# A change to a kernel

A Trainium2 kernel in raw Bass. Each change is traced through the code before it is run; then its result is given, and at the end why.

## The inputs

From the reference program:

~~~python
kernel_name = 'mk_adj_ffn_d1_adj_r2_02df37'
~~~

The reference program's inputs, by name, type and shape:

~~~text
x: float32 [128, 128, 256]
adj: float32 [128, 128, 128]
L0_gnn_Wv: float32 [256, 256]
L0_gnn_bv: float32 [256]
L0_gnn_aw: float32 [512, 1]
L0_gnn_ab: float32 [1]
L0_gnn_Wk: float32 [3, 256, 256]
L0_gnn_bk: float32 [3, 256]
L0_ffn_switch_w: float32 [16, 256]
L0_ffn_switch_b: float32 [16]
L0_ffn_expert_w: float32 [16, 256, 256]
L0_ffn_expert_b: float32 [16, 256]
~~~

## The kernel

This version passes the check below. Parts that the changes do not touch are left out, as marked.

~~~python
from contextlib import ExitStack
import concourse.bass as bass
from concourse import mybir
P = 128
ALU = mybir.AluOpType
ACT = mybir.ActivationFunctionType
F32 = mybir.dt.float32
F32R = mybir.dt.float32r
BF16 = mybir.dt.bfloat16
U32 = mybir.dt.uint32
I32 = mybir.dt.int32
AX_X = mybir.AxisListType.X
# ... lines 13 to 16 left out
BODY = 16
G = 4
FILL_AT = 1
NOWHERE = 1.0e6
LAG_X1 = 2
# ... lines 22 to 30 left out
def graph_then_experts(nc, x, adj, WvT, bv, aw, ab, Wk, bk, swT, sb_, ewT, eb, out):
    B, N, D = x.shape
    KT = D // P
    E = swT.shape[1]
    TOK = B * N
# ... lines 36 to 40 left out
    ROW = D + 4
# ... lines 42 to 44 left out
    PASSES = B // BODY
    RB, RI, RY = 4, 8, 8
    EPP = 2
    NB = BODY // G
    NG = B // G
    WOVEN = B + 1 - FIRST_STEP * G - LAG_TILE
# ... lines 51 to 53 left out
    assert N == P and Wk.shape[0] == 3 and B % BODY == 0 and G == 4
    rowbuf = nc.dram_tensor("rowbuf", [ROWS, ROW], F32, kind="Internal").ap()
    parts = nc.dram_tensor("parts", [2, E, D], F32R, kind="Internal").ap()
    with ExitStack() as ctx:
        def sb(name, shape, dt=F32):
            return ctx.enter_context(nc.sbuf_tensor(name, shape, dt))
        def psum(name):
            return ctx.enter_context(nc.psum_tensor(name, [P, 512], F32))
        def sem(name):
            return ctx.enter_context(nc.semaphore(name))
        ps_z0 = [psum("ps_z0a"), psum("ps_z0b")]
# ... lines 65 to 69 left out
        ps_log, ps_tile = ps_lg
        ps_bx = [*ps_z12, ps_tile]
        ps_by = ps_z0
        ident = sb("ident", [P, P])
        onesf = sb("onesf", [P, P])
        steps_bf = sb("steps_bf", [P, P], BF16)
        before_bf = sb("before_bf", [P, P], BF16)
        two_ones = sb("two_ones", [P, P], F32R)
        rev = sb("rev", [P, G, E])
        swb = sb("swb", [P, E])
        sw = sb("sw", [P, KT, E])
# ... lines 81 to 85 left out
        abt = sb("abt", [P, 1])
        cvec = sb("cvec", [P, NV])
        csum = sb("csum", [P, 2])
        cjs = sb("cjs", [P, 2])
        w12r = lent[:, 0:4, :].rearrange("p (t k) d -> p t (k d)", t=KT)
        w12h = sb("w12h", [P, KT, 2 * D], F32R)
        w12l = sb("w12l", [P, KT, 2 * D], F32R)
        lent_w = sb("lent_w", [P, KT * W0C])
        w0r = lent_w[:].rearrange("p (t d) -> p t d", t=KT)
# ... lines 95 to 104 stand in the diff
        ebp = sb("ebp", [P, E * D], F32R)
        ewr = sb("ewr", [P, EPP, KT, D])
        ewh = sb("ewh", [P, E, KT, D], F32R)
        ewl = sb("ewl", [P, E, KT, D], F32R)
        xin = sb("xin", [P, BODY, D])
        ain = sb("ain", [P, BODY, N])
        rows = sb("rows", [P, BODY, ROW])
        rin = sb("rin", [P, RI, ROW])
        od = sb("od", [P, 2 * G, D])
# ... lines 114 to 130 left out
        tt = sb("tt", [P, 2, N])
        z2 = sb("z2", [P, 2, D])
        z1 = sb("z1", [P, 2, D])
        st2 = sb("st2", [P, 2, 6])
        mv2 = sb("mv2", [P, 2 * G, 2])
# ... lines 136 to 170 left out
        past = lent_w[:, 0:LASTS * E].rearrange("p (t e) -> p t e", e=E)
        pick = lent_b[:, 0:LASTS * E].rearrange("p (t e) -> p t e", e=E)
        most = sb("most", [P, E])
        kept = sb("kept", [P, E + 1])
        fall = sb("fall", [P, E])
        base = sb("base", [P, LASTS])
        stop = sb("stop", [P, LASTS])
        over = sb("over", [P, LASTS])
        mask = sb("mask", [P, LASTS])
# ... lines 180 to 186 stand in the diff
        s_ebz = sem("s_ebz")
        d_ew = [sem(f"d_ew{q}") for q in range(EPP)]
        d_x = [sem(f"d_x{q}") for q in range(NB)]
        d_a = [sem(f"d_a{q}") for q in range(NB)]
        d_fill = sem("d_fill")
        d_scat = [sem(f"d_scat{q}") for q in range(NB)]
        d_out = [sem(f"d_out{q}") for q in range(2)]
        s_fill = sem("s_fill")
        s_passed = sem("s_passed")
        s_pc = sem("s_pc")
        s_vc = sem("s_vc")
# ... lines 198 to 221 left out
        s_tz1 = sem("s_tz1")
        s_x1 = sem("s_x1")
        s_st2 = sem("s_st2")
        s_mv2 = sem("s_mv2")
        s_ve2 = sem("s_ve2")
        s_r2 = sem("s_r2")
        s_sws = sem("s_sws")
# ... lines 229 to 242 left out
        s_odw = sem("s_odw")
# ... lines 244 to 266 left out
        def valid(it, rel):
            return not isinstance(it, int) or 0 <= it * BODY + rel < B
        def ge(eng, s, value):
            if not isinstance(value, int) or value > 0:
                eng.wait_ge(s, value)
        def alone(eng):
            eng.sem_inc(s_passed, 1)
# ... lines 274 to 281 left out
        def woven(it, k):
            i = it * BODY + k - FIRST_STEP * G - LAG_TILE
            return i if 0 <= i < WOVEN else None
        def tailed(it, k):
            i = it * BODY + k - (B + 1 + REST) + WOVEN
# ... lines 287 to 300 left out
        def _(sp):
# ... lines 302 to 304 left out
            def load(c, q):
                sp.dma_start(xin[:, q * G:(q + 1) * G, :], xd[c]).then_inc(d_x[q], 16)
                sp.dma_start(ain[:, q * G:(q + 1) * G, :], ad[c]).then_inc(d_a[q], 16)
            def load_expert(e):
                if e >= EPP:
                    sp.wait_ge(s_ewl, (e - EPP + 1) * KT)
                sp.dma_start(ewr[:, e % EPP], ewT[e].rearrange("(t p) f -> p t f", p=P)).then_inc(d_ew[e % EPP], 16)
            sp.dma_start(xin[:, 0:G, :], xd[0]).then_inc(d_x[0], 16)
            sp.dma_start(wvt, WvT.rearrange("(t p) d -> p t d", p=P)).then_inc(d_v, 16)
# ... lines 314 to 321 stand in the diff
                sp.dma_start(w12r[:, kt, D:2 * D], Wk[1, ks, :]).then_inc(d_w, 16)
                sp.dma_start(w0r[:, kt, 0:D], Wk[0, ks, :]).then_inc(d_w, 16)
            sp.dma_start(xin[:, G:2 * G, :], xd[1]).then_inc(d_x[1], 16)
            sp.dma_start(ain[:, 0:G, :], ad[0]).then_inc(d_a[0], 16)
            sp.dma_start(swb[:], sb_.rearrange("(a o) -> a o", a=1).to_broadcast([P, E])).then_inc(d_w, 16)
# ... lines 327 to 334 stand in the diff
                load(q, q)
            load_expert(1)
            sp.wait_ge(s_eb, 2)
            sp.dma_start(parts[0].bitcast(F32), ebh[:].bitcast(F32)).then_inc(d_ebp, 16)
            sp.dma_start(parts[1].bitcast(F32), ebl[:].bitcast(F32)).then_inc(d_ebp, 16)
            sp.wait_ge(d_ebp, 32)
            sp.wait_ge(s_ebz, 1)
            sp.dma_start(ebp[0:2, :].bitcast(F32), parts.rearrange("r e d -> r (e d)").bitcast(F32)).then_inc(d_ebp, 16)
            def store(c):
                sp.wait_ge(s_odw, (c + 1) * G)
                par = c % 2
                sp.dma_start(outd[c], od[:, par * G:(par + 1) * G, :]).then_inc(d_out[par], 16)
            def load_tile(i):
                if i >= RI:
                    sp.wait_ge(b_fin, i - RI + 1)
                first = sp.value_load(tab_row[0:1, i:i + 1], min_val=0, max_val=TOP)
                sp.dma_start(rin[:, i % RI, :], rowbuf[bass.ds(first, P, E), :]).then_inc(d_row[i % RI], 16)
            def load_step(c):
                sp.wait_ge(d_scat[c % NB], 16 * G * (c // NB + 1))
                if c == FIRST_STEP:
                    sp.wait_ge(d_fill, 16)
                if c >= FIRST_STEP:
                    sp.wait_ge(s_tab, c - FIRST_STEP + 1)
                    for i in range((c - FIRST_STEP) * G, (c - FIRST_STEP + 1) * G):
                        load_tile(i)
            for c in range(NG + 3):
# ... lines 361 to 366 left out
                if c + NB < NG:
                    sp.wait_ge(s_x1, (c + 1) * G)
# ... lines 369 to 373 left out
            sp.wait_ge(s_tab, NG - FIRST_STEP + 1)
            for i in range(STEPPED, NT):
                load_tile(i)
            for par in range(2):
                sp.wait_ge(d_out[par], 16 * (B // G // 2))
            for r in range(RY):
                sp.wait_ge(b_sc[r], 16 * len(range(r, NT, RY)))
        @block.gpsimd
        def _(pool):
            pool.memset(fill, 0.0).then_inc(s_pc, 1)
            pool.wait_ge(s_pc, 1)
            pool.memset(rin[:, RI - 1, TOKEN:ROW], NOWHERE).then_inc(s_fill, 1)
            pool.memset(onesf[:], 1.0).then_inc(s_pc, 1)
            pool.memset(steps_bf[:], float(E)).then_inc(s_pc, 1)
            pool.memset(mhalf[:], -0.5).then_inc(s_pc, 1)
# ... lines 389 to 396 stand in the diff
            pool.affine_select(before_bf[:], steps_bf[:], pattern=[[1, P]], compare_op=ALU.is_gt, fill=0.0,
                               base=0, channel_multiplier=-1).then_inc(s_pc, 1)
            pool.iota(rev[:], pattern=[[0, G], [-1, E]], base=E, channel_multiplier=0,
                      allow_small_or_imprecise_dtypes=True).then_inc(s_pc, 1)
            pool.iota(pos[:, 1, G * E:(G + 1) * E], pattern=[[1, E]], base=0, channel_multiplier=0,
                      allow_small_or_imprecise_dtypes=True).then_inc(s_pc, 1)
            pool.iota(rows[:, 0:G, TOKEN], pattern=[[P, G]], base=0, channel_multiplier=1,
                      allow_small_or_imprecise_dtypes=True).then_inc(s_tok, 1)
            def slot_fn(it, k):
                g = k + LEAD_X0
                if valid(it, g):
                    q = g // G % 2
                    if g % G == 0:
                        pool.wait_ge(s_ve1, bat(it, g) + 1)
                        pool.tensor_tensor(r1[:, q, :], ve1[:, q, :], mhalf[:], ALU.pow).then_inc(s_r1, 1)
                        pool.wait_ge(s_r1, bat(it, g) + 1)
                    ge(pool, s_x0t, it * BODY + g - 1)
                    alone(pool)
                    pool.tensor_scalar(x0[:, g % 2, :], xin[:, g % BODY, :], nm1[:, q, g % G:g % G + 1],
                                       r1[:, q, g % G:g % G + 1], ALU.add, ALU.mult).then_inc(s_x0, 1)
                i = woven(it, k - 1)
                if i is not None:
                    scatter(i)
                g = k - LAG_X1 - G
                if g % G == 0 and valid(it, g):
                    r = g % BODY
                    pool.wait_ge(s_ve2, bat(it, g) + 1)
                    pool.tensor_tensor(rows[:, r:r + G, RSTD], ve2[:, g // G % 2, :], mhalf[:],
                                       ALU.pow).then_inc(s_r2, 1)
                g = k - LAG_OUT
                if valid(it, g):
                    r = g % BODY
                    b2 = g // G % 2
                    i = b2 * G + g % G
                    if it * BODY + g == 0:
                        pool.wait_ge(d_fill, 16)
                        alone(pool)
                    if g % G == 0:
                        pool.wait_ge(s_slot, bat(it, g) + 1)
                        if not (isinstance(it, int) and it == 0 and g == 0):
                            pool.wait_ge(s_tok, bat(it, g))
                            alone(pool)
                            rp = (r - G) % BODY
                            pool.tensor_scalar(rows[:, r:r + G, TOKEN], rows[:, rp:rp + G, TOKEN],
                                               float(G * P), None, ALU.add).then_inc(s_tok, 1)
                        pool.wait_ge(s_tok, bat(it, g) + 1)
                        alone(pool)
                    pool.indirect_dma_start(
                        out=rowbuf, out_offset=bass.IndirectOffsetOnAxis(ap=idx[:, i:i + 1], axis=0),
                        in_=rows[:, r, :], in_offset=None, bounds_check=last_row, oob_is_err=False,
                    ).then_inc(d_scat[r // G], 16)
                if it * BODY + k > B:
                    i = tailed(it, k)
                    if i is not None and i > WOVEN:
# ... lines 451 to 472 left out
            pool.memset(ones_e[:], 1.0).then_inc(s_tk, 1)
            pool.memset(full[:], 0).then_inc(s_tk, 1)
            pool.memset(start[:], 0.0).then_inc(s_tk, 1)
            pool.memset(kept[:], 0.0).then_inc(s_tk, 1)
            pool.memset(step_u[:], 0.0).then_inc(s_tk, 1)
            pool.wait_ge(s_tk, 9)
            pool.iota(step_u[:, :, E - 1], pattern=[[TILE_U, LASTS]], base=TILE_U, channel_multiplier=0,
                      allow_small_or_imprecise_dtypes=True).then_inc(s_tk, 1)
# ... lines 481 to 494 stand in the diff
                gx = k - LAG_XFT
                if it == 0 and k == FILL_AT:
                    act.dma_start(rowbuf[0:E * P].rearrange("(p o) r -> p o r", o=E),
                                  fill.rearrange("p (o r) -> p o r", o=1).to_broadcast([P, E, ROW])).then_inc(d_fill, 16)
                if valid(it, g):
                    act.wait_ge(s_x0t, it * BODY + g + 1)
                    act.copy(xth[:, g % 2, :], ps_xt[:, 0:D]).then_inc(s_x0h, 1)
                if valid(it, gx):
# ... lines 503 to 505 left out
                if valid(it, g):
                    act.wait_ge(s_tt, it * BODY + g + 1)
                    act.copy(tt[:, g % 2, :], ps_t[:, P:2 * P]).then_inc(s_tte, 1)
                go = k - LAG_OUT
                if valid(it, go):
                    b2 = go // G % 2
                    j = go % G
                    if j == 0:
                        act.wait_ge(s_slot, bat(it, go) + 1)
                        ge(act, d_out[b2], 16 * 2 * it + 16 * ((go // G - b2) // 2))
                    act.activation(od[:, b2 * G + j, :], rows[:, go % BODY, 0:D], ACT.Identity,
                                   bias=oc[:, b2, j:j + 1], scale=oa[:, b2, j:j + 1]).then_inc(s_odw, 1)
                if valid(it, g):
                    act.wait_ge(s_tz2, it * BODY + g + 1)
                    act.copy(z1[:, g % 2, :], ps_z12[g % 2][:, D:2 * D]).then_inc(s_z1, 1)
                i = woven(it, k)
                if i is not None:
                    high(i)
                g = k
                if valid(it, g):
                    act.wait_ge(s_st, it * BODY + g + 1)
                    ge(act, s_em, it * BODY + g - 1)
                    act.activation(e1[:, g % 2, :], ps_t[:, 0:P], ACT.Exp, bias=svs[:, g % 2, 1:2])
                    act.activation(e2[:, g % 2, :], ps_t[:, 0:P], ACT.Exp, bias=svs[:, g % 2, 2:3],
# ... lines 530 to 532 left out
                g = k - LAG_X1 - G + 1
                if g % G == 0 and valid(it, g):
                    q = g // G % 2
                    act.wait_ge(s_mv2, it * BODY + g + G)
                    act.mul(nm2[:, q, :], mv2[:, q * G:(q + 1) * G, 0], -1.0)
                    act.add(ve2[:, q, :], mv2[:, q * G:(q + 1) * G, 1], EPS).then_inc(s_ve2, 1)
                g = k + LEAD_STATS - G
                if g % G == 0 and valid(it, g):
# ... lines 541 to 543 left out
                    act.add(ve1[:, q, :], mv1[:, q * G:(q + 1) * G, 1], EPS).then_inc(s_ve1, 1)
# ... lines 545 to 549 left out
                if m is not None:
                    act.wait_ge(d_ew[m // KT % EPP], 16 * (m // KT // EPP + 1))
                    act.copy(piece(ewh_f, m), staged(m)).then_inc(s_ewh, 1)
                i = woven(it, k + 1)
                if i is not None:
                    norm(i)
                if it * BODY + k == B + 1:
                    for i in range(3):
                        norm(WOVEN + i)
                if it * BODY + k == B + REST:
# ... lines 560 to 562 left out
                if i is not None:
                    tile(i)
            def norm(i):
                act.wait_ge(d_row[i % RI], 16 * (i // RI + 1))
                ge(act, b_xt, before_in(i) + 1)
                if i == WOVEN:
                    act.wait_ge(s_x0t, B)
                act.activation(x0[:, xr(i), :], rin[:, i % RI, 0:D], ACT.Identity, bias=rin[:, i % RI, NMR:NMR + 1],
# ... lines 571 to 579 left out
                    norm(i + 3)
            phase_a(act, slot_fn, -LEAD_STATS, LAG_OUT)
            for i in range(WOVEN + LAG_OUT - REST - 1, NT):
                tile(i)
        @block.vector
        def _(dve):
            vc = [0]
            def link(ins):
                vc[0] += 1
# ... lines 589 to 599 stand in the diff
                for kt in range(KT):
                    dve.tensor_copy(w0r[:, kt, D:D + 2], ps_set[:, 2 * kt:2 * kt + 2])
                link(dve.tensor_copy(cjs[:], ps_set[:, 2 * KT:2 * KT + 2]))
                link(dve.tensor_scalar(w0r[:, :, D + 2], w0r[:, :, D + 1], SLOPE, None, ALU.mult))
                link(dve.tensor_copy(w0h[:], w0r))
                link(dve.tensor_tensor(w0l[:], w0r, w0h[:].bitcast(F32), ALU.subtract))
                link(dve.tensor_tensor(csum[:, 0:1], cjs[:, 0:1], cjs[:, 1:2], ALU.add))
                link(dve.tensor_tensor(cvec[:, 1:2], csum[:, 0:1], abt[:], ALU.add))
                link(dve.tensor_scalar(cvec[:, 2:3], cvec[:, 1:2], SLOPE, None, ALU.mult))
            def expert_biases(it, k):
                if isinstance(it, int) and it == 0 and k == 0:
                    dve.wait_ge(d_eb, 16)
                    dve.tensor_copy(ebh[:], ebr[:]).then_inc(s_eb, 1)
                if isinstance(it, int) and it == 0 and k == 1:
                    dve.wait_ge(s_eb, 1)
                    dve.tensor_tensor(ebl[:], ebr[:], ebh[:].bitcast(F32), ALU.subtract).then_inc(s_eb, 1)
            def slot_fn(it, k):
                def n(rel):
                    return it * BODY + rel + 1
                def step(lag):
                    c, rest = divmod(it * BODY + k - lag, G)
                    return c if rest == 0 and FIRST_STEP <= c < NG - 1 else None
                counts, chooses = step(LAG_ROUTE + 3), step(LAG_ROUTE + 4)
                names, advances = step(LAG_ROUTE + 5), step(LAG_ROUTE + 6)
                gr = k - LAG_ROUTE
                gp = gr - 1
                routes = gr % G == 0 and valid(it, gr)
                places = gp % G == 0 and valid(it, gp)
                gf = gp - 1
# ... lines 629 to 644 stand in the diff
                    sum_probs(it, gp)
                if completes:
                    norm_field(it, gf)
                g = k + LEAD_XT
                if valid(it, g):
                    dve.wait_ge(s_x0h, n(g))
                    if valid(it, k - LAG_XFT):
                        dve.wait_ge(s_xfe, n(k - LAG_XFT))
                    dve.tensor_tensor(xtl[:, g % 2, :], ps_xt[:, 0:D], xth[:, g % 2, :].bitcast(F32),
                                      ALU.subtract).then_inc(s_x0l, 1)
                if counts is not None:
                    backlog(counts)
                if chooses is not None:
                    picked(chooses)
                if names is not None:
                    tile_experts(names)
                if advances is not None:
                    advanced(advances)
                if it * BODY + k == 2:
                    centred()
                if routes:
                    add_bias(it, gr)
                if places:
                    probability(it, gp)
                if completes:
                    dropped(it, gf)
                g = k - LAG_X1
                if valid(it, g):
                    dve.wait_ge(s_x1, n(g))
                    dve.bn_stats(st2[:, g % 2, :], rows[:, g % BODY, 0:D]).then_inc(s_st2, 1)
                if routes:
                    top_logit(it, gr)
                if counts is not None:
                    whole_tiles(counts)
                g = k
                if valid(it, g):
                    dve.wait_ge(s_z0, n(g))
                    dve.tensor_tensor(svs[:, g % 2, :], ps_z0[g % 2][:, D:W0C], cvec[:], ALU.add).then_inc(s_sv, 1)
                if counts is not None:
                    running(counts)
                if chooses is not None:
                    tile_rows(chooses)
                if names is not None:
                    reached(names)
                if routes:
                    differences(it, gr)
                if completes:
                    default_factors(it, gf)
                g = k - LAG_X1
                if valid(it, g):
                    dve.wait_ge(s_st2, n(g))
                    alone(dve)
                    dve.bn_aggr(mv2[:, g % (2 * G), :], st2[:, g % 2, :]).then_inc(s_mv2, 1)
                g = k + LEAD_STATS - 1
                if valid(it, g):
                    dve.wait_ge(s_st1, n(g))
                    alone(dve)
                    dve.bn_aggr(mv1[:, g % (2 * G), :], st1[:, g % 2, :]).then_inc(s_mv1, 1)
                if counts is not None:
                    starts(counts)
                    passed(counts)
                if names is not None:
                    limits(names)
                if routes:
                    candidates(it, gr)
# ... lines 710 to 712 left out
                if valid(it, g):
                    if g % G == 0:
                        dve.wait_ge(d_x[g % BODY // G], 16 * it + 16 * (g // BODY) + 16)
                    dve.bn_stats(st1[:, g % 2, :], xin[:, g % BODY, :]).then_inc(s_st1, 1)
                if counts is not None:
                    rises(counts)
                i = woven(it, k)
                if i is not None:
                    low(i)
                m = piece_at(it, k)
                if m is not None:
                    dve.wait_ge(s_ewh, m + 1)
                    dve.tensor_tensor(piece(ewl_f, m), staged(m), piece(ewh_f, m).bitcast(F32),
                                      ALU.subtract).then_inc(s_ewl, 1)
                if counts is not None:
                    steps(counts)
                if routes:
                    first_candidate(it, gr)
                g = k
                c = g % 2
                if valid(it, g):
                    dve.wait_ge(s_e, n(g))
                    dve.tensor_tensor(em[:, c, :], e1[:, c, :], e2[:, c, :], ALU.max).then_inc(s_em, 1)
                if routes:
                    one_hot(it, gr)
                if places:
                    positions(it, gp)
                if valid(it, g):
                    dve.wait_ge(s_em, n(g))
                    if g % G == 0:
                        dve.wait_ge(d_a[g // G], 16 * it + 16)
                    dve.tensor_tensor_reduce(al[:, c, :], ain[:, g % BODY, :], em[:, c, :], 1.0, ROW_EPS,
                                             ALU.mult, ALU.add, rs[:, c:c + 1]).then_inc(s_al, 1)
                if places:
                    own_positions(it, gp)
                if valid(it, g):
                    dve.wait_ge(s_al, n(g))
                    dve.reciprocal(ri[:, c:c + 1], rs[:, c:c + 1]).then_inc(s_ri, 1)
                if places:
                    own_rows(it, gp)
                if valid(it, g):
                    dve.wait_ge(s_ri, n(g))
                    dve.tensor_scalar(tm[:, c, :], al[:, c, :], ri[:, c:c + 1], None, ALU.mult).then_inc(s_tm, 1)
                expert_biases(it, k)
                s = it * BODY + k
                if s == B + REST:
                    for i in range(2):
                        low(WOVEN + i)
                i = tailed(it, k)
                if i is not None:
                    tile(i)
                if s == B + LAG_ROUTE - 1:
                    last_step(NG - 1)
                if s == B + LAG_ROUTE:
                    last_tiles()
            NRO = 11
            def over_experts(v):
                return v.rearrange("p (g o) -> p g o", o=1).to_broadcast([P, G, E])
            def per_expert(v):
                return v.rearrange("p (g e) -> p g e", e=E)
            def centred():
                dve.wait_ge(s_sws, 1)
                dve.scalar_tensor_tensor(
                    swc[:], ps_log[:, 2 * G * E:2 * G * E + E].rearrange("p (o e) -> p o e", o=1)
                    .to_broadcast([P, KT, E]), -1.0 / D, sw[:], ALU.mult, ALU.add).then_inc(s_swc, 1)
            def scaled_logits(it, g):
# ... lines 779 to 782 left out
                dve.tensor_tensor(lg[:], per_expert(ps_log[:, g // G % 2 * G * E:(g // G % 2 + 1) * G * E]),
                                  over_experts(rows[:, r:r + G, RSTD]), ALU.mult).then_inc(s_lgr, 1)
            def add_bias(it, g):
                b = bat(it, g)
                dve.wait_ge(s_lgr, b + 1)
                dve.tensor_tensor(lg[:], lg[:], swb[:].rearrange("p (o e) -> p o e", o=1).to_broadcast([P, G, E]),
                                  ALU.add).then_inc(s_lgb, 1)
# ... lines 790 to 792 left out
            def differences(it, g):
                dve.wait_ge(s_ro, bat(it, g) * NRO + 1)
                dve.tensor_tensor(df[:], lg[:], over_experts(mx[:]), ALU.subtract).then_inc(s_df, 1)
# ... lines 796 to 804 left out
            def sum_probs(it, g):
                dve.wait_ge(s_ex, bat(it, g) + 1)
                dve.tensor_reduce(sx[:], ex[:], AX_X, ALU.add).then_inc(s_ro, 1)
            def probability(it, g):
                r = g % BODY
                dve.wait_ge(s_ro, bat(it, g) * NRO + 4)
                dve.reciprocal(rows[:, r:r + G, PROB], sx[:]).then_inc(s_ro, 1)
            def positions(it, g):
                b2 = g // G % 2
                dve.wait_ge(s_pre, bat(it, g) + 1)
                if not isinstance(it, int) or g + it * BODY > 0:
                    dve.wait_ge(s_pos, bat(it, g))
                dve.tensor_tensor(
                    per_expert(pos[:, b2, :]), per_expert(ps_t[:, 2 * P:2 * P + (G + 1) * E]),
                    pos[:, 1 - b2, G * E:(G + 1) * E].rearrange("p (o e) -> p o e", o=1)
                    .to_broadcast([P, G + 1, E]), ALU.add).then_inc(s_pos, 1)
# ... lines 821 to 825 left out
            def own_rows(it, g):
                dve.wait_ge(s_ro, bat(it, g) * NRO + 6)
                dve.tensor_reduce(slot[:], sel[:], AX_X, ALU.add).then_inc(s_ro, 1)
            def fields(it, g):
                r = g % BODY
                return bat(it, g), g // G % 2, r, rows[:, r:r + G, :]
# ... lines 832 to 840 left out
            def default_factors(it, g):
                b, b2, r, f = fields(it, g)
                ge(dve, s_odw, it * BODY + g - G)
# ... lines 844 to 846 left out
                dve.tensor_scalar(oa[:, b2, :], pr[:], 1.0, None, ALU.add)
            def row_of_token(it, g):
                b, b2, r, f = fields(it, g)
                ge(dve, d_scat[(r // G - 2) % NB], it * 16 * G + 16 * G * ((g // G - 2) // NB + 1))
                dve.scalar_tensor_tensor(idx[:, b2 * G:(b2 + 1) * G], far[:], float(E * P), slot[:], ALU.add,
                                         ALU.add).then_inc(s_slot, 1)
            NPK = 12
            def by_tile(v, n):
                return v.rearrange("p (t o) -> p t o", o=1).to_broadcast([P, n, E])
            def by_expert(v, n):
                return v.rearrange("p (o e) -> p o e", o=1).to_broadcast([P, n, E])
# ... lines 858 to 861 left out
            def backlog(c):
# ... lines 863 to 867 left out
                dve.scalar_tensor_tensor(left[:], count_of(c), float(TOP), done[:], ALU.min,
                                         ALU.subtract).then_inc(s_pick, 1)
# ... lines 870 to 872 left out
            def running(c):
                after(c, 2)
                dve.tensor_tensor_scan(upto[:], ones_e[:], full[:], 0.0, ALU.mult, ALU.add).then_inc(s_pick, 1)
            def starts(c):
                after(c, 3)
                dve.tensor_tensor(start[:, 0:E], done[:], upto[:, 0:E], ALU.subtract).then_inc(s_pick, 1)
# ... lines 879 to 881 left out
            def rises(c):
                after(c, 4)
                dve.tensor_tensor(rise[:], start[:, 0:E], start[:, 1:1 + E], ALU.subtract).then_inc(s_pick, 1)
            def steps(c):
                after(c, 6)
                dve.tensor_tensor(pick[:, 0:G, :], step_u[:, 0:G, :], by_expert(rise[:], G),
                                  ALU.add).then_inc(s_pick, 1)
# ... lines 889 to 891 left out
            def tile_rows(c):
                after(c, 8)
                i = (c - FIRST_STEP) * G
                with nc.allow_low_precision(reason="whole numbers, summed in float32 and below 2**24"):
                    dve.tensor_reduce(tab_row[:, i:i + G], pick[:, 0:G, :], AX_X, ALU.add).then_inc(s_pick, 1)
# ... lines 897 to 901 left out
            def reached(c):
                dve.scalar_tensor_tensor(want[:], start[:, 0:E], float(G * TILE_U), done[:], ALU.add,
                                         ALU.max).then_inc(s_pick, 1)
            def limits(c):
                dve.tensor_tensor(have[:], full[:, 1:1 + E], done[:], ALU.add).then_inc(s_pick, 1)
# ... lines 907 to 923 left out
            def last_tiles():
                def link(n, ins):
                    ins.then_inc(s_pick, 1)
                    after(NG, n)
                after(NG, 0)
                count = count_of(NG - 1)
                link(1, dve.scalar_tensor_tensor(left[:], count, float(TOP), done[:], ALU.min, ALU.subtract))
                link(2, dve.tensor_scalar(left[:], left[:], float(TILE_U - E), None, ALU.add))
                link(3, dve.tensor_scalar(full[:, 1:1 + E], left[:], -TILE_U, None, ALU.bitwise_and))
                link(4, dve.tensor_tensor_scan(upto[:], ones_e[:], full[:], 0.0, ALU.mult, ALU.add))
                link(5, dve.tensor_tensor(start[:, 0:E], done[:], upto[:, 0:E], ALU.subtract))
                link(6, dve.tensor_tensor(rise[:], start[:, 0:E], start[:, 1:1 + E], ALU.subtract))
                link(7, dve.tensor_tensor(past, by_expert(upto[:, 1:1 + E], LASTS), by_tile(nth[:], LASTS),
                                          ALU.is_gt))
                link(8, dve.tensor_tensor(pick, step_u[:], by_expert(rise[:], LASTS), ALU.add))
                link(9, dve.tensor_tensor(pick, pick, past, ALU.mult))
                link(10, dve.tensor_reduce(base[:], pick, AX_X, ALU.add))
                link(11, dve.tensor_tensor(kept[:, 0:E], count, most[:], ALU.min))
                link(12, dve.tensor_tensor(fall[:], kept[:, 0:E], kept[:, 1:1 + E], ALU.subtract))
                link(13, dve.tensor_tensor(pick, past, by_expert(fall[:], LASTS), ALU.mult))
                link(14, dve.tensor_reduce(stop[:], pick, AX_X, ALU.add))
                link(15, dve.tensor_tensor(tab_row[:, STEPPED:NT], base[:], stop[:], ALU.min))
                link(16, dve.tensor_tensor(over[:], base[:], stop[:], ALU.subtract))
                link(17, dve.tensor_scalar(mask[:], over[:], p16[:, 0:1], float(TOK), ALU.subtract, ALU.mult))
                dve.tensor_scalar(tab_exp[:, STEPPED:NT], tab_row[:, STEPPED:NT], E - 1, None,
                                  ALU.bitwise_and).then_inc(s_tab, 1)
            def low(i):
                dve.wait_ge(b_hi, i + 1)
                src = ps_tile if i < WOVEN else ps_bx[i % 3]
                dve.tensor_tensor(xtl[:, xr(i), :], src[:, 0:D], xth[:, xr(i), :].bitcast(F32),
                                  ALU.subtract).then_inc(b_lo, 1)
            def finish(i):
                c, r = i % RY, i % RI
                src = ps_tile[:, D:2 * D] if i < WOVEN else ps_by[i % 2][:, 0:D]
                dve.wait_ge(b_y, i + 1)
                ge(dve, b_sc[c], 16 * (i // RY))
                if i < STEPPED:
                    dve.tensor_copy(tok[:, c:c + 1], rin[:, r, TOKEN:ROW])
                else:
                    dve.tensor_tensor(tok[:, c:c + 1], rin[:, r, TOKEN:ROW], mask[:, i - STEPPED:i - STEPPED + 1],
                                      ALU.max)
                dve.scalar_tensor_tensor(yo[:, c, :], src, rin[:, r, PROB:PROB + 1],
                                         rin[:, r, 0:D], ALU.mult, ALU.add).then_inc(b_fin, 1)
            def tile(i):
# ... lines 968 to 974 stand in the diff
            for k in range(-LEAD_STATS, -LEAD_STATS + G + 1):
                slot_fn(0, k)
            set_up()
            phase_a(dve, slot_fn, -LEAD_STATS + G + 1, LAG_OUT)
            for i in range(WOVEN + LAG_OUT - REST - 1, NT):
                tile(i)
        @block.tensor
        def _(pe):
            pe.wait_ge(d_v, 16 * 4)
            pe.wait_ge(s_vc, KT)
# ... lines 985 to 988 left out
            for t in range(KT):
                mm = pe.matmul(ps_set[:, 2 * KT:2 * KT + 2], bvb[:, t, :], awt[:, :, t],
                               start=(t == 0), stop=(t == KT - 1))
            mm.then_inc(s_pe0, 1)
            def product(psum_out, part, lhs_h, lhs_l, rhs_h, rhs_l, start=False, stop=False):
                return pe.matmul(psum_out, lhs_l if part == 2 else lhs_h, rhs_l if part == 1 else rhs_h,
                                 start=start, stop=stop, skip_group_check=True)
            PARTS = [(part, t) for part in range(3) for t in range(KT)]
            def slot_fn(it, k):
                def n(rel):
                    return it * BODY + rel + 1
                c = k % 2
                def times_w(psum_out, w_h, w_l, steps, stop):
                    for part, t in steps:
                        ts = slice(t * P, (t + 1) * P)
                        mm = product(psum_out, part, xth[:, c, ts], xtl[:, c, ts], w_h[:, t, :], w_l[:, t, :],
                                     start=(part == 0 and t == 0), stop=stop and (part, t) == PARTS[-1])
                    return mm
# ... lines 1007 to 1012 left out
                if valid(it, gx):
                    pe.wait_ge(s_x1, n(gx))
                    for t in range(KT):
                        mm = pe.transpose(ps_xt[:, D + t * P:D + (t + 1) * P], rows[:, gx % BODY, t * P:(t + 1) * P],
                                          ident[:])
                    mm.then_inc(s_xft, 1)
                if valid(it, g):
                    pe.wait_ge(s_x0, n(g))
                    for t in range(KT):
                        mm = pe.transpose(ps_xt[:, t * P:(t + 1) * P], x0[:, g % 2, t * P:(t + 1) * P], ident[:])
# ... lines 1023 to 1030 stand in the diff
                g = k - 1
                d = g % 2
                if valid(it, g):
                    pe.wait_ge(s_tm, n(g))
                    gr = k - LAG_ROUTE - 2
                    if gr % G == 0 and valid(it, gr):
                        pe.wait_ge(s_pos, bat(it, gr) + 1)
# ... lines 1038 to 1044 stand in the diff
                    pe.wait_ge(s_z2, n(g))
                    pe.matmul(ps_z12[d][:, D:2 * D], tt[:, d, :], z2[:, d, :], start=False, stop=True,
                              skip_group_check=True).then_inc(s_tz2, 1)
                i = woven(it, k)
                if i is not None:
                    turn(i)
                gr = k - LAG_ROUTE - 1
                if gr % G == 0 and valid(it, gr):
                    pe.wait_ge(s_oh, bat(it, gr) + 1)
# ... lines 1054 to 1057 left out
                    for sh in range(1, G + 1):
                        pe.matmul(ps_t[:, o + sh * E:o + (G + 1) * E], steps_bf[:], ohf[:, 0:(G + 1 - sh) * E],
                                  start=(sh == 1), stop=False, skip_group_check=True)
                    pe.matmul(ps_t[:, o:o + G * E], before_bf[:], ohf, start=False, stop=True,
                              skip_group_check=True).then_inc(s_pre, 1)
                if valid(it, k):
                    times_w(ps_z12[c][:], w12h, w12l, PARTS[3:4], False)
                    pe.wait_ge(s_sv, n(k))
                    pe.transpose(ps_t[:, 0:P], svs[:, c, 0:1].to_broadcast([P, P]), ident[:]).then_inc(s_st, 1)
                    times_w(ps_z12[c][:], w12h, w12l, PARTS[4:], True).then_inc(s_z12, 1)
                if valid(it, gx):
                    j = gx % G
                    b2 = gx // G % 2
                    pe.wait_ge(s_xfe, n(gx))
                    if it * BODY + gx == 0:
                        pe.wait_ge(s_swc, 1)
                    if j == 0:
                        ge(pe, s_lgr, bat(it, gx))
                    for t in range(KT):
                        mm = pe.matmul(ps_log[:, (b2 * G + j) * E:(b2 * G + j + 1) * E], xft[:, t * P:(t + 1) * P], swc[:, t, :],
                                       start=(t == 0), stop=(t == KT - 1), skip_group_check=True)
                    if j == G - 1:
# ... lines 1080 to 1090 stand in the diff
                        mm = pe.matmul(ps_log[:, 2 * G * E:2 * G * E + E], onesf[:], sw[:, t, :],
                                       start=(t == 0), stop=(t == KT - 1))
                    mm.then_inc(s_sws, 1)
                i = woven(it, k)
                if i is not None:
                    expert(i)
                if it * BODY + k == B + REST:
                    for i in range(2):
                        turn(WOVEN + i)
                i = tailed(it, k)
                if i is not None:
                    tile(i)
            def turn(i):
                if i < WOVEN:
                    ge(pe, b_fin, i)
                else:
                    pe.wait_ge(b_lo, i - 2)
                if i == WOVEN:
                    pe.wait_ge(s_z1, B)
                    pe.wait_ge(b_fin, WOVEN)
                pe.wait_ge(b_xf, i + 1)
                dst = ps_tile if i < WOVEN else ps_bx[i % 3]
                for t in range(KT):
                    mm = pe.transpose(dst[:, t * P:(t + 1) * P], x0[:, xr(i), t * P:(t + 1) * P], ident[:])
                mm.then_inc(b_xt, 1)
            def expert(i):
                if i == 0:
# ... lines 1118 to 1124 stand in the diff
                e = pe.value_load(tab_exp[0:1, i:i + 1], min_val=0, max_val=E - 1)
                pe.wait_ge(b_lo, i + 1)
                y = ps_tile[:, D:2 * D] if i < WOVEN else ps_by[i % 2][:, 0:D]
                c = xr(i)
                for part, t in PARTS:
                    ts = slice(t * P, (t + 1) * P)
                    w = bass.ds(e * EW + t * D, D)
                    product(y, part, xth[:, c, ts], xtl[:, c, ts], ewh_f[:, w], ewl_f[:, w],
                            start=(part == 0 and t == 0))
                pe.matmul(y, two_ones[:], ebp[:, bass.ds(e * D, D)], start=False, stop=True,
                          skip_group_check=True).then_inc(b_y, 1)
# ... lines 1136 to 1142 left out
def kernel(x, adj, L0_gnn_Wv, L0_gnn_bv, L0_gnn_aw, L0_gnn_ab, L0_gnn_Wk, L0_gnn_bk, L0_ffn_switch_w,
# ... lines 1144 to 1148 left out
    ins = {
        "x": x, "adj": adj, "WvT": np.transpose(L0_gnn_Wv), "bv": np.transpose(np.reshape(L0_gnn_bv, (-1, P))),
        "aw": np.transpose(np.reshape(L0_gnn_aw, (-1, P))), "ab": L0_gnn_ab,
        "Wk": L0_gnn_Wk, "bk": L0_gnn_bk, "swT": np.transpose(L0_ffn_switch_w), "sb": L0_ffn_switch_b,
# ... lines 1153 to 1164 left out
~~~

## The check

Each version is built for the chip and then run in the instruction-level simulator with its race detector on. The run must end, and the outputs must be finite and agree with the reference within bounds. A version can fail by a data race, a semaphore race, a deadlock, NaN or inf, wrong values, a read of memory that it has not written, or a refusal by the build. The simulator fills memory that was never written with NaN and refuses most reads of bytes that still belong to an earlier tile.

## Change 1, to the kernel above

~~~diff
--- before.py
+++ after.py
@@ -95,10 +95,9 @@
         w0h = sb("w0h", [P, KT, W0C], F32R)
         w0l = sb("w0l", [P, KT, W0C], F32R)
         lent_b = sb("lent_b", [P, 3 * D])
-        bkr = lent_b[0:2, :].rearrange("p (k d) -> p k d", k=3)
-        bks = sb("bks", [2, 2, D])
-        bkh = sb("bkh", [P, D], F32R)
-        bkl = sb("bkl", [2, D], F32R)
+        bkr = lent_b[:].rearrange("p (k d) -> p k d", k=3)
+        bias = sb("bias", [P, D])
+        hb = sb("hb", [P, 2, D])
         ebr = sb("ebr", [E, D])
         ebh = sb("ebh", [E, D], F32R)
         ebl = sb("ebl", [E, D], F32R)
@@ -180,7 +179,7 @@
         p16 = sb("p16", [P, 1])
         d_v = sem("d_v")
         d_w = sem("d_w")
-        d_bkh = sem("d_bkh")
+        s_hb = sem("s_hb")
         d_eb = sem("d_eb")
         d_ebp = sem("d_ebp")
         s_eb = sem("s_eb")
@@ -314,8 +313,7 @@
             sp.dma_start(awt[:], aw.rearrange("p (h t) -> p h t", h=2)).then_inc(d_v, 16)
             sp.dma_start(bvt[:], bv).then_inc(d_v, 16)
             sp.dma_start(abt[:], ab.rearrange("(a o) -> a o", a=1).to_broadcast([P, 1])).then_inc(d_v, 16)
-            for r in range(2):
-                sp.dma_start(bkr[r:r + 1, :, :], bk.rearrange("(a k) d -> a k d", a=1)).then_inc(d_w, 16)
+            sp.dma_start(bkr, bk.rearrange("(a k) d -> a k d", a=1).to_broadcast([P, 3, D])).then_inc(d_w, 16)
             for kt in range(KT):
                 ks = slice(kt * P, (kt + 1) * P)
                 sp.dma_start(w12r[:, kt, 0:D], Wk[2, ks, :]).then_inc(d_w, 16)
@@ -327,8 +325,6 @@
             sp.dma_start(sw[:], swT.rearrange("(t p) e -> p t e", p=P)).then_inc(d_w, 16)
             sp.dma_start(ain[:, G:2 * G, :], ad[1]).then_inc(d_a[1], 16)
             sp.dma_start(ebr[:], eb).then_inc(d_eb, 16)
-            sp.wait_ge(s_vc, KT + 4)
-            sp.dma_start(bkh[1:2, :].bitcast(F32), bkl[0:1, :].bitcast(F32)).then_inc(d_bkh, 16)
             load(2, 2)
             load_expert(0)
             for q in range(3, NB):
@@ -389,8 +385,7 @@
             pool.memset(cvec[:], 0.0).then_inc(s_pc, 1)
             pool.memset(w0r[:, :, D:W0C], 0.0).then_inc(s_pc, 1)
             pool.memset(two_ones[:].bitcast(F32), 0.0).then_inc(s_pc, 1)
-            pool.memset(bkh[:].bitcast(F32), 0.0).then_inc(s_pc, 1)
-            pool.wait_ge(s_pc, 8)
+            pool.wait_ge(s_pc, 7)
             pool.memset(two_ones[0:2, :].bitcast(F32), 1.0).then_inc(s_pc, 1)
             pool.affine_select(ident[:], onesf[:], pattern=[[1, P]], compare_op=ALU.is_equal, fill=0.0,
                                base=0, channel_multiplier=-1).then_inc(s_pc, 1)
@@ -481,14 +476,14 @@
             last_row = pool.to_reg(ROWS - 1)
             top_row = pool.to_reg(TOK - 1)
             pool.memset(ebp[:].bitcast(F32), 0.0).then_inc(s_ebz, 1)
-            pool.wait_ge(s_pc, 13)
+            pool.wait_ge(s_pc, 12)
             phase_a(pool, slot_fn, -LEAD_X0, LAG_OUT)
             for i in range(WOVEN + LAG_OUT - REST - 2, NT):
                 scatter(i)
         @block.scalar
         def _(act):
             act.wait_ge(s_fill, 1)
-            act.wait_ge(d_w, 16 * (3 * KT + 4))
+            act.wait_ge(d_w, 16 * (3 * KT + 3))
             act.copy(w12h[:], w12r).then_inc(s_wh, 1)
             def slot_fn(it, k):
                 g = k + LEAD_XT
@@ -589,11 +584,9 @@
                 ins.then_inc(s_vc, 1)
                 dve.wait_ge(s_vc, vc[0])
             def set_up():
-                dve.wait_ge(d_w, 16 * (3 * KT + 4))
-                link(dve.tensor_tensor(bks[:, 0, :], bkr[:, 0, :], bkr[:, 1, :], ALU.add))
-                link(dve.tensor_tensor(bks[:, 1, :], bks[:, 0, :], bkr[:, 2, :], ALU.add))
-                link(dve.tensor_copy(bkh[0:2, :], bks[:, 1, :]))
-                link(dve.tensor_tensor(bkl[:], bks[:, 1, :], bkh[0:2, :].bitcast(F32), ALU.subtract))
+                dve.wait_ge(d_w, 16 * (3 * KT + 3))
+                link(dve.tensor_tensor(bias[:], bkr[:, 0, :], bkr[:, 1, :], ALU.add))
+                link(dve.tensor_tensor(bias[:], bias[:], bkr[:, 2, :], ALU.add))
                 dve.wait_ge(s_wh, 1)
                 link(dve.tensor_tensor(w12l[:], w12r, w12h[:].bitcast(F32), ALU.subtract))
                 dve.wait_ge(s_pe0, 1)
@@ -629,16 +622,22 @@
                 completes = gf % G == 0 and valid(it, gf)
                 g = k - LAG_X1
                 if valid(it, g):
+                    dve.wait_ge(s_tz1, n(g))
+                    if g > 1 or it > 0:
+                        dve.wait_ge(s_x1, it * BODY + g - 1)
+                    dve.tensor_tensor(hb[:, g % 2, :], ps_z0[g % 2][:, 0:D], bias[:], ALU.add).then_inc(s_hb, 1)
+                i = woven(it, k - 1)
+                if i is not None:
+                    finish(i)
+                g = k - LAG_X1
+                if valid(it, g):
                     r = g % BODY
-                    dve.wait_ge(s_tz1, n(g))
                     if g % G == 0:
                         ge(dve, d_scat[r // G], it * 16 * G + 16 * G * (g // BODY))
                         ge(dve, s_odw, it * BODY + g - BODY + G)
-                    dve.scalar_tensor_tensor(rows[:, r, 0:D], ps_z0[g % 2][:, 0:D], 0.0, xin[:, r, :],
-                                             ALU.max, ALU.add).then_inc(s_x1, 1)
-                i = woven(it, k - 1)
-                if i is not None:
-                    finish(i)
+                    dve.wait_ge(s_hb, n(g))
+                    dve.scalar_tensor_tensor(rows[:, r, 0:D], hb[:, g % 2, :], 0.0, xin[:, r, :], ALU.max,
+                                             ALU.add).then_inc(s_x1, 1)
                 if routes:
                     scaled_logits(it, gr)
                 if places:
@@ -968,7 +967,7 @@
                 if i + 2 < NT:
                     low(i + 2)
                 finish(i)
-            dve.wait_ge(s_pc, 13)
+            dve.wait_ge(s_pc, 12)
             dve.wait_ge(d_v, 16 * 4)
             for t in range(KT):
                 link(dve.tensor_scalar(bvb[:, t, :], onesf[:], bvt[:, t:t + 1], None, ALU.mult))
@@ -1023,8 +1022,8 @@
                     mm.then_inc(s_x0t, 1)
                 if valid(it, k):
                     if isinstance(it, int) and it * BODY + k == 0:
-                        pe.wait_ge(d_w, 16 * (3 * KT + 4))
-                        pe.wait_ge(s_vc, KT + 12)
+                        pe.wait_ge(d_w, 16 * (3 * KT + 3))
+                        pe.wait_ge(s_vc, KT + 10)
                     if valid(it, k - 2):
                         pe.wait_ge(s_z1, n(k - 2))
                     times_w(ps_z12[c][:], w12h, w12l, PARTS[:3], False)
@@ -1038,7 +1037,7 @@
                     pe.transpose(ps_t[:, P:2 * P], tm[:, d, :], ident[:]).then_inc(s_tt, 1)
                 if valid(it, k):
                     if valid(it, k - 2):
-                        pe.wait_ge(s_x1, n(k - 2))
+                        pe.wait_ge(s_hb, n(k - 2))
                     times_w(ps_z0[c][:, 0:W0C], w0h, w0l, PARTS, True).then_inc(s_z0, 1)
                 if valid(it, g):
                     pe.wait_ge(s_tte, n(g))
@@ -1080,11 +1079,7 @@
                         mm.then_inc(s_log, 1)
                 if valid(it, g):
                     pe.wait_ge(s_z1, n(g))
-                    pe.matmul(ps_z0[d][:, 0:D], tt[:, d, :], z1[:, d, :], start=False, stop=False,
-                              skip_group_check=True)
-                    if isinstance(it, int) and it * BODY + g == 0:
-                        pe.wait_ge(d_bkh, 16)
-                    pe.matmul(ps_z0[d][:, 0:D], two_ones[:], bkh[:], start=False, stop=True,
+                    pe.matmul(ps_z0[d][:, 0:D], tt[:, d, :], z1[:, d, :], start=False, stop=True,
                               skip_group_check=True).then_inc(s_tz1, 1)
                 if it * BODY + k == 1:
                     for t in range(KT):
@@ -1118,7 +1113,7 @@
                     pe.wait_ge(d_ebp, 48)
                     pe.wait_ge(s_ewl, E * KT)
                 if i == WOVEN:
-                    pe.wait_ge(s_x1, B)
+                    pe.wait_ge(s_hb, B)
                 if i >= WOVEN + 2:
                     pe.wait_ge(b_fin, i - 1)
                 pe.wait_ge(s_tab, step_of(i))
~~~

### Trace

1. The hunks in order.
 - Allocation: `bkr` grows to all 128 partitions of `lent_b`. `bks`, `bkh` and `bkl` go, `bias` [P, D] and `hb` [P, 2, D] come.
 - Semaphores: `d_bkh` goes, `s_hb` comes.
 - SP: two `bk` loads become one broadcast load on `d_w`.
 - SP: the wait on `s_vc` at KT + 4 and the `bkh` row copy go.
 - Pool: the `bkh` memset goes, and the wait drops 8 to 7.
 - Pool tail wait 13 to 12, and ACT `d_w` 3KT+4 to 3KT+3.
 - DVE `set_up`: four links become two.
 - DVE slot: a new add from `ps_z0` into `hb`, then `finish`, then the max and add into `rows`.
 - DVE `s_pc` wait 13 to 12.
 - PE: `d_w` and `s_vc` constants, now 3KT+3 and KT+10.
 - PE: reuse of `ps_z0` waits on `s_hb`.
 - PE: the bias matmul goes, and the `z1` matmul carries `stop=True` and `s_tz1`.
 - PE: `expert(WOVEN)` waits `s_hb` at B.

2. `s_pc`. Increments before the inner wait are now `fill` 1, `onesf` 2, `steps_bf` 3, `mhalf` 4, `cvec` 5, `w0r` 6, `two_ones` 7. That meets 7. Then `two_ones[0:2]` 8, `ident` 9, `before_bf` 10, `rev` 11, `pos` 12. The final total is 12, so both 12 waits are reachable and full.

3. `d_w`. Loads: one `bk`, three per `kt`, `swb` and `sw`, so 3KT + 3. Each visible wait asks for the whole total times 16, so no partial DMA count is trusted, which is what the Trainium skill's DMA page demands.

4. `s_vc`. KT links for `bvb`, then two for `bias` (KT+2), `w12l` +3, `cjs` +4, the SLOPE column +5, `w0h` +6, `w0l` +7, `csum` +8, `cvec` column 1 +9, column 2 +10. PE waits for KT + 10, the last. The unlinked `w0r` copies precede a linked instruction as before.

5. Does `bkr` over all of `lent_b` collide with anything? The old view already took every column on partitions 0 and 1. The printed alias is `pick`, written by DVE from `steps` on, after `set_up` waited for `d_w` and linked both bias adds. The in-place second add, reading and writing `bias`, follows the first link's wait and is element for element. A full-partition alias through left-out lines would have overlapped the old rows too. The source `[1, 3, D]` is broadcast to `[P, 3, D]`, matching `bkr`.

6. Is `bias` written before the first `hb`? `set_up` runs after slots up to `-LEAD_STATS + G`; LEAD_STATS is left out. The first `hb` is at k = 2 and waits `s_tz1` ≥ 1. PE reaches that only after `s_vc` KT + 10, inside `set_up`. If k = 2 came before `set_up`, the earlier version, whose x1 also waited on `s_tz1` in that slot, would have hung. The bias is ready, and every `link` waits for completion.

7. The SP wait removal. `load(2, 2)` and `load_expert(0)` now start sooner. They write `xin`, `ain` and `ewr`, each its own `sb` allocation and a first write of those slots. `w12r` lives in `lent` and `w0r` in `lent_w`, separate from all three. The bias expert DMA still waits `s_eb` 2. Later SP reads of the table wait on `s_tab`. Nothing printed leaned on the removed wait except the removed copy.

8. `hb` hand run.
 - it = 0, g = 0 (k = 2): waits `s_tz1` ≥ 1, no `s_x1` wait, writes half 0, `s_hb` = 1. Then `s_hb` ≥ 1, the max and add into `rows[:, 0]`, `s_x1` = 1.
 - g = 1: half 1, first use, no wait needed.
 - g = 2: waits `s_x1` ≥ 1, the reader of g = 0, so half 0 is free.
 - it = 1, k = 0, if lags carry into the next body: g = -2, element 14, `s_tz1` ≥ 15, `s_x1` ≥ 13, the reader of element 12. Correct parity.
 - it = 1, g = 0: `it > 0` holds, wait 15, the reader of element 14.
 - last element B - 1: waits `s_x1` ≥ B - 2, the reader of B - 3.
 The read after write has its own `s_hb` wait, needed since the Trainium skill's VectorE page says the DRAIN does not make this safe. Could `it` be symbolic and break `it > 0`? `phase_a` is left out, but Pool's slot already evaluates `it * BODY + k > B` bare and `woven` chains comparisons on the same value, so the new test asks nothing different of it.

9. PSUM reuse. PE slot k writes `ps_z0[k%2]` after `s_hb` n(k-2), which completes when the only late reader of columns 0:D is done. Columns D:W0C were read by the `svs` add, and PE waited `s_sv` n(k-2) in its slot k-2. The other operand of the max and add is now `hb`, so no bank is read after `s_hb`. In the last phase `ps_by` is `ps_z0`; `expert(WOVEN)` waits `s_hb` at B, covering both banks. The bank rule of the Trainium skill's PSUM page is met here.

10. Accumulation. `times_w(..., w0h, w0l, PARTS, True)` starts with `start=True` in the bank. The `z1` matmul has `start=False` on columns whose bits those writes set, so it adds. `s_tz1` is now on that last write. Removing the `two_ones` x `bkh` product leaves z0 without bias, and `hb` adds bk0 + bk1 + bk2 in fp32 before the max. The value is the same up to rounding. `two_ones` is still set for the experts.

11. Other readers of x1. SP overwrites `xin` after `s_x1` (c+1)*G, and `xin` is read by the max and add that raises `s_x1`. The `rows` transposes and `bn_stats` also stay on `s_x1`. The waits on `d_scat` and `s_odw` stand ahead of the `rows` write, so those rows are free.

12. Does x1 after `finish` close a cycle? At DVE slot k, `finish(i)` with i = woven(k-1) waits `b_y` i+1, raised by `expert(i)` at the end of PE slot k-1. That slot needs x1 only for k-1-LAG_XFT. LAG_XFT is left out, but the `gx` transpose stands ahead of `s_tz1` for k-1 in one PE slot, so the old code needed LAG_XFT ≥ 2. The need is at most x1 of k-3, from DVE slot k-1. PE's slot k wait on `s_hb` n(k-2) is met before `finish`.

13. Could `expert(i)` hang on SP held at `s_x1`? Its row load is consumed by ACT `norm(i)` at slot k-2, before ACT's slot k-1 copy `z1` of element k-2, on which `s_tz1` for k-2 and so x1(k-2) depended already. `low(i)` and the `ewl` pieces it needs lie in DVE slots up to k-1, since slot k's come after `finish` in both orders. `s_tab` updates likewise come from earlier slots. `b_sc` concerns i - 8, whose `b_fin` was raised eight slots back. No edge returns to x1(k-2).

14. Legality and space. The add takes one PSUM and one SBUF input, and the max and add takes two SBUF inputs, all starting at partition 0, outputs fp32 in SBUF. Per partition 16D bytes go and 12D come, so space shrinks. The semaphore count is unchanged.

15. Weighing. No fault was found. The riskiest access is the write of `hb[:, g % 2, :]` over the half read two elements earlier, closed by `dve.wait_ge(s_x1, it * BODY + g - 1)`; the riskiest order is `finish` ahead of x1, closed by steps 12 and 13. What remains is a wait in left-out lines that still carries an old total. The forecast is a pass.

Verdict before the run: it passes the check (chance of passing: 90 in 100).

### Result

The version passed the check. It also gave the right result on a Trainium2 chip.

## Why change 1 passed

A near version was refused by the build:

~~~text
ValueError: I-2522: Engine Pool is invalid for TensorScalarPtr instruction. Must be DVE. A scalar_tensor_tensor runs only on the Vector engine (DVE), and the compiler refuses the program. Use nc.vector.scalar_tensor_tensor
  line 489, in _: phase_a(pool, slot_fn, -LEAD_X0, LAG_OUT)
  line 262, in phase_a: run(0, first, BODY)
  line 261, in run: slot_fn(it, k)
  line 419, in slot_fn: pool.scalar_tensor_tensor(rows[:, r, 0:D], hb[:, g % 2, :], 0.0, xin[:, r, :], ALU.max,
~~~

From that version to this one (the hunks that bear on the fault; 6 others are left out):

~~~diff
--- before.py
+++ after.py
@@ -410,13 +410,4 @@
                     pool.tensor_scalar(x0[:, g % 2, :], xin[:, g % BODY, :], nm1[:, q, g % G:g % G + 1],
                                        r1[:, q, g % G:g % G + 1], ALU.add, ALU.mult).then_inc(s_x0, 1)
-                g = k - LAG_X1
-                if valid(it, g):
-                    r = g % BODY
-                    if g % G == 0:
-                        ge(pool, d_scat[r // G], it * 16 * G + 16 * G * (g // BODY))
-                        ge(pool, s_odw, it * BODY + g - BODY + G)
-                    pool.wait_ge(s_hb, it * BODY + g + 1)
-                    pool.scalar_tensor_tensor(rows[:, r, 0:D], hb[:, g % 2, :], 0.0, xin[:, r, :], ALU.max,
-                                              ALU.add).then_inc(s_x1, 1)
                 i = woven(it, k - 1)
                 if i is not None:
@@ -633,10 +624,19 @@
                 if valid(it, g):
                     dve.wait_ge(s_tz1, n(g))
-                    ge(dve, s_x1, it * BODY + g - 1)
-                    alone(dve)
+                    if g > 1 or it > 0:
+                        dve.wait_ge(s_x1, it * BODY + g - 1)
                     dve.tensor_tensor(hb[:, g % 2, :], ps_z0[g % 2][:, 0:D], bias[:], ALU.add).then_inc(s_hb, 1)
                 i = woven(it, k - 1)
                 if i is not None:
                     finish(i)
+                g = k - LAG_X1
+                if valid(it, g):
+                    r = g % BODY
+                    if g % G == 0:
+                        ge(dve, d_scat[r // G], it * 16 * G + 16 * G * (g // BODY))
+                        ge(dve, s_odw, it * BODY + g - BODY + G)
+                    dve.wait_ge(s_hb, n(g))
+                    dve.scalar_tensor_tensor(rows[:, r, 0:D], hb[:, g % 2, :], 0.0, xin[:, r, :], ALU.max,
+                                             ALU.add).then_inc(s_x1, 1)
                 if routes:
                     scaled_logits(it, gr)
~~~

The place most open to a break is the new two-stage x1, meaning the engine that runs its second stage and the two halves of `hb`. The passing version issues `dve.scalar_tensor_tensor(rows[:, r, 0:D], hb[:, g % 2, :], ...)` on the Vector engine. The near version issued the same operation as `pool.scalar_tensor_tensor`, and the build answered with I-2522: "Engine Pool is invalid for TensorScalarPtr instruction. Must be DVE." That rule comes from the message. All operands were in SBUF, so the GpSimd ban on PSUM was not the cause.

Data order rests on printed code. `dve.wait_ge(s_hb, n(g))` orders the read of `hb` behind its write. `dve.wait_ge(s_x1, it * BODY + g - 1)` holds the write of `hb[:, g % 2, :]` until the element two back has been read; for element 2 it asks for 1. PE reuses `ps_z0[c]` only after `s_hb` for k - 2. PE's start wait, `pe.wait_ge(s_vc, KT + 10)`, equals KT plus ten links.

The near version's other differences, among them the six hunks left out above, lay behind the refusal and were not run.

The trace in hindsight. The forecast was right. Steps 8, 9, 12 and 13 carried it: reuse of `hb`, reuse of `ps_z0`, and `finish` ahead of x1. Recounted: `s_pc` 12, `d_w` 3KT + 3, `s_vc` KT + 10, 16D bytes out against 12D in. Step 14 checked memories and partitions but did not say that `scalar_tensor_tensor` must stay on DVE, the one point the near version failed on. Step 6 leaned on the unseen LEAD_STATS, step 8 on `phase_a`, step 12 on LAG_XFT (inferred as at least 2 from the old order), and step 13 on the unprinted index of the ACT `z1` copy. The simulator pass settles the doubts about deadlock and stale totals there; the chip's right result is separate evidence.

To carry over. When an elementwise stage is split in two, check which engine may run each opcode (`scalar_tensor_tensor` only on DVE, by the build's message), then check that the buffer between them has a wait for the write and one for its reuse two elements later.
